# A change to a kernel

A Trainium2 kernel in Tile for eight cores. Each change is traced through the code before it is run; then its result is given, and at the end why.

## The inputs

From the reference program:

~~~python
kernel_name = 'mk_macaron_d1_jaxref_r8_5e2197'
~~~

The reference program's inputs, by name, type and shape, before any split over the cores:

~~~text
L0_attn_x: bfloat16 [2, 512, 256]
L0_attn_wq: bfloat16 [2048, 256]
L0_attn_wk: bfloat16 [512, 256]
L0_attn_wv: bfloat16 [512, 256]
L0_attn_wo: bfloat16 [256, 2048]
L0_ffn_gate_w: bfloat16 [32, 256]
L0_ffn_Wg: bfloat16 [32, 256, 96]
L0_ffn_Wu: bfloat16 [32, 256, 96]
L0_ffn_Wd: bfloat16 [32, 96, 256]
L0_ffn_cWg: bfloat16 [16, 256, 128]
L0_ffn_cWu: bfloat16 [16, 256, 128]
L0_ffn_cWd: bfloat16 [16, 128, 256]
~~~

## The kernel

This version passes the check below. Parts that the changes do not touch are left out, as marked.

~~~python
import numpy as np
from concourse import mybir, bass
from concourse.libnrt import PhysicalAddress, get_dma_mask_from_physical, logical_to_physical_core_id
from concourse.kernels.custom_comms.operand import DstId, remote_transfer
F32 = mybir.dt.float32
BF = mybir.dt.bfloat16
H = mybir.dt.float16
OP = mybir.AluOpType
ACT = mybir.ActivationFunctionType
P = 128
S = 512
D = 256
EPS = 1e-5
def input_shard_spec():
    four = ("core_b", "hbm")
    return {
        "L0_attn_x": ("core_a", None, None),
        "L0_attn_wq": (four, None),
        "L0_attn_wk": (four, None),
        "L0_attn_wv": (four, None),
        "L0_attn_wo": (None, four),
    }
def _rope_tables():
    inv = 1.0 / 10000.0 ** (np.arange(0, 128, 2, dtype=np.float32) / np.float32(128))
    fr = np.arange(S, dtype=np.float32)[:, None] * inv[None, :].astype(np.float32)
    cos = np.cos(fr).T
    sin = np.sin(fr).T
    cosT = np.concatenate([cos, cos], 0)
    sinS = np.concatenate([sin, -sin], 0)
    return cosT, sinS
def _peers(arm, n):
    lg = arm.logical
    first = lg - lg % n
    return [logical_to_physical_core_id(l, arm.node_id_4, trn_type="TRN2") for l in range(first, first + n)]
def _masks(ps, dsts, per):
    taken, out = 0, []
    for pd in dsts:
        free = get_dma_mask_from_physical(ps, pd) & ~taken
        mine = [e for e in range(16) if free >> e & 1][:per]
        assert len(mine) == per, (ps, pd, hex(free))
        m = sum(1 << e for e in mine)
        taken |= m
        out.append(m)
    return out
def _to(pd, mask, sem, src, dst):
    pa = PhysicalAddress.from_phys(pd)
    return remote_transfer(dst_ids=[DstId(rid=pa.rid, pnc=pa.pnc)], dma_engine_mask=mask, remote_sem=sem.sem, src=src, dst=dst)
def kernel(tc, ins, outs):
    nc = tc.nc
    ins = {k: v[tuple(slice(None) for _ in v.shape)] for k, v in ins.items()}
    x_in = ins["L0_attn_x"].rearrange("b s d -> (b s) d")
# ... lines 52 to 60 left out
    SEM_OUT = 4
    SYNC = mybir.DependencyInfo(mybir.DependencyClass.Sync, mybir.DependencyReason.DATA)
# ... lines 63 to 68 left out
    ):
        x4 = cp.tile([P, 4, D], BF, name="x4")
# ... lines 71 to 73 left out
        gw_sb = cp.tile([64, D], BF, name="gw_sb")
        nc.scalar.dma_start(out=gw_sb[:], in_=gate_w.unsqueeze(0).broadcast_to((2, 32, D)))
        pid = nc.sync.partition_id()
        q4 = nc.sync.snap(pid % 4)
        wg_t, wu_t, wd_t, cg_t, cu_t, cd_t = [], [], [], [], [], []
        def load_chunk(c):
            e8 = nc.sync.snap(((q4 + c) % 4) * 8)
            e4 = nc.sync.snap(((q4 + c) % 4) * 4)
            wg_t.append([wp.tile([P, 2, 4, 96], BF, name=f"wg{c}_{g}") for g in range(2)])
            wu_t.append([wp.tile([P, 2, 4, 96], BF, name=f"wu{c}_{g}") for g in range(2)])
            wd = wp.tile([P, 2, 3, D], BF, name=f"wd{c}")
            cg = wp.tile([P, 2, 4, P], BF, name=f"cg{c}")
            cu = wp.tile([P, 2, 4, P], BF, name=f"cu{c}")
            cd = wp.tile([P, 4, D], BF, name=f"cd{c}")
            wd_t.append(wd)
            cg_t.append(cg)
            cu_t.append(cu)
            cd_t.append(cd)
            for g in range(2):
                for ts, src in ((wg_t[c], Wg), (wu_t[c], Wu)):
                    yield nc.sync.dma_start(out=ts[g][:], in_=src[bass.ds(e8 + 4 * g, 4)].rearrange("e (p k) i -> p k e i", k=2))
                if g == 0:
                    yield nc.sync.dma_start(
                        out=wd[:],
                        in_=Wd[bass.ds(e8, 8)].rearrange("e i h -> (e i) h").rearrange("(g p t) h -> p g t h", g=2, p=P),
                    )
            for t, src in ((cg, cWg), (cu, cWu)):
                yield nc.sync.dma_start(out=t[:], in_=src[bass.ds(e4, 4)].rearrange("e (p k) i -> p k e i", k=2))
            yield nc.sync.dma_start(out=cd[:], in_=cWd[bass.ds(e4, 4)].rearrange("e i h -> (e i) h").rearrange("(p t) h -> p t h", p=P))
        def gated(loads, mark, n=99):
            for i, ld in enumerate(loads):
                if mark is not None:
                    tc.add_manual_dep(ld.ins, mark.ins.name, SYNC, reason="weights wait for the exchange")
                if i + 1 == n:
                    break
        gated(load_chunk(0), None)
        xb = cp.tile([P, D], BF, name="xb")
        nc.sync.dma_start(out=xb[:], in_=x_in[bass.ds(nc.sync.snap(q4 * P), P), :])
        wqkv = wp.tile([P, 6, D], BF, name="wqkv")
        nc.sync.dma_start(out=wqkv[:, 0:4], in_=wq.rearrange("(h p) d -> p h d", p=P))
        nc.sync.dma_start(out=wqkv[:, 4], in_=wk)
        nc.sync.dma_start(out=wqkv[:, 5], in_=wv)
        wo_sb = wp.tile([P, 2, S], BF, name="wo_sb")
        nc.sync.dma_start(out=wo_sb[:], in_=wo.rearrange("(k p) e -> p k e", p=P))
        cs = cp.tile([P, 2, S], H, name="cs")
        decay = cp.tile([P, 4, S], H, name="decay")
        def later_loads():
            nc.sync.dma_start(out=cs[:], in_=cs_c[:, :, :])
            nc.sync.dma_start(out=decay[:], in_=decay_c[bass.ds(q4, 1), :, :, :].rearrange("r p g s -> p (r g) s"))
            chunk1 = load_chunk(1)
            gated(chunk1, None, 4)
            return chunk1
        def expert_tiles(c):
            res = []
            for g in range(2):
                gv = wg_t[c][g][:].rearrange("p k e i -> p k (e i)").rearrange("p k (r t) -> p t k r", t=3)
                uv = wu_t[c][g][:].rearrange("p k e i -> p k (e i)").rearrange("p k (r t) -> p t k r", t=3)
                res.append([(gv[:, t], uv[:, t], wd_t[c][:, g, t, :]) for t in range(3)])
            gv = cg_t[c][:].rearrange("p k e i -> p k (e i)").rearrange("p k (r t) -> p t k r", t=4)
            uv = cu_t[c][:].rearrange("p k e i -> p k (e i)").rearrange("p k (r t) -> p t k r", t=4)
            res.append([(gv[:, t], uv[:, t], cd_t[c][:, t, :]) for t in range(4)])
            return res
        ident = cp.tile([P, P], BF, name="ident")
        nc.vector.memset(ident[:], 0.0)
        nc.gpsimd.affine_select(out=ident[:], in_=ident[:], compare_op=OP.not_equal, fill=1.0, base=0, pattern=[[-1, P]], channel_multiplier=1)
        identh = cp.tile([P, P], H, name="identh")
        nc.vector.tensor_copy(identh[:], ident[:])
        mhalf = cp.tile([P, 4], F32, name="mhalf")
        nc.vector.memset(mhalf[:], -0.5)
        zero = cp.tile([P, 1], F32, name="zero")
        nc.vector.memset(zero[:], 0.0)
        nc.scalar.activation(zero[:], zero[:], ACT.Silu)
        first8 = nc.scalar.snap((nc.scalar.partition_id() % 4) * 8)
        wz = cp.tile([P, S], H, name="wz")
        nc.vector.memset(wz[:], 0.0)
        def warm(n, tag="misc"):
            ps = pp.tile([P, S], F32, name="warm", tag=tag, bufs=2)
            for i in range(int(np.ceil(n))):
                w = min(S, int(S * (n - i)))
                nc.tensor.matmul(ps[:, :w], lhsT=wz[:, :P], rhs=wz[:, :w], start=True, stop=True)
        warm(3)
        xrT = cp.tile([P, 4, 2, P], BF, name="xrT")
        gwT = cp.tile([P, 2, 32], BF, name="gwT")
        gwTf = cp.tile([P, 2, 32], F32, name="gwTf")
        mone = cp.tile([P, P], BF, name="mone")
        nc.vector.memset(mone[:], -1.0)
        def transposed(src, dst, j, eng, idt, tag):
            tp = pp.tile([P, 2, 2, P], src.dtype, name="tp4", tag=tag, bufs=2)
            for t in range(2):
                sv = src[:, 2 * j + t].rearrange("t (p k) -> t k p", k=2)
                for k in range(2):
                    nc.tensor.transpose(tp[:, t, k, :], sv[:, k, :], idt[:])
            eng(dst[:, 2 * j : 2 * j + 2], tp[:])
        transposed(x4, xrT, 0, nc.scalar.copy, ident, "g")
        gps = pp.tile([P, 2, 64], BF, name="gps", tag="acc", bufs=2)
        gw_v = gw_sb[:].rearrange("e (p k) -> e k p", k=2)
        for k in range(2):
            nc.tensor.transpose(gps[:, k, :], gw_v[:, k, :], ident[:64, :64])
        nc.scalar.copy(gwT[:], gps[:, :, bass.ds(first8, 32)])
        warm(1.2)
        transposed(x4, xrT, 1, nc.scalar.copy, ident, "u")
        warm(0.75)
        gsp = pp.tile([P, 32], F32, name="gsp", tag="acc", bufs=2)
        for k in range(2):
            nc.tensor.matmul(gsp[:], lhsT=mone[:], rhs=gwT[:, k, :], start=k == 0, stop=k == 1)
        gneg = cp.tile([P, 32], F32, name="gneg")
        lp1 = pp.tile([P, 4, 32], F32, name="lp1", tag="misc", bufs=2)
        def logits1(j):
            for t in range(2 * j, 2 * j + 2):
                for k in range(2):
                    nc.tensor.matmul(lp1[:, t, :], lhsT=xrT[:, t, k, :], rhs=gwT[:, k, :], start=k == 0, stop=k == 1)
        logits1(0)
        identf = cp.tile([P, P], F32, name="identf")
        f_all = cp.tile([P, 4, D], H, name="f_all")
        xT_all = cp.tile([P, 4, 2, P], H, name="xT_all")
        rs_all = cp.tile([P, 4], F32, name="rs_all")
        y_all = cp.tile([P, 4, D], H, name="y_all")
        SPLIT = 128
        o_v = [cp.tile([P, 7, w], BF, name=f"o_all{j}") for j, w in enumerate((SPLIT, D - SPLIT))]
        for t in o_v:
            nc.vector.memset(t[:], 0.0)
        def ln_stats(views, mv, rs):
            n = len(views)
            st = sp.tile([P, n, 6], F32, name=f"st{n}")
            for t, v in enumerate(views):
                nc.vector.bn_stats(st[:, t, :], v)
            for t in range(n):
                nc.vector.bn_aggr(mv[:, t, :], st[:, t, :])
            nc.vector.tensor_scalar_add(rs, mv[:, :, 1], EPS)
            nc.gpsimd.tensor_tensor(rs, rs, mhalf[:, :n], OP.pow)
        def stat_tiles(name, n):
            return cp.tile([P, n, 2], F32, name="mv" + name), cp.tile([P, n], F32, name="rs" + name)
        mvA, rsA = stat_tiles("A", 4)
        mv1, rs1 = stat_tiles("B", 1)
        mv2, rs2 = stat_tiles("C", 1)
        cw_pad = {n: cp.tile([P, n, P], H, name=f"cw{n}") for n in (1, 4)}
        for t in cw_pad.values():
            nc.gpsimd.memset(t[:], 0.0)
        def routing(lp, n, cwT, mv, rs):
            lg = sp.tile([P, n, 32], F32, name=f"lg{n}")
# ... lines 214 to 218 left out
            top = sp.tile([P, n, 8], F32, name=f"top{n}")
# ... lines 220 to 222 left out
            z = sp.tile([P, n, 32], F32, name=f"z{n}")
# ... lines 224 to 228 left out
            th = sp.tile([P, n, 32], F32, name=f"th{n}")
            nc.scalar.activation(th[:], z[:], ACT.Tanh, scale=0.5)
            msk = sp.tile([P, n, 32], F32, name=f"msk{n}")
            nc.vector.tensor_tensor(msk[:], lg[:], top[:, :, 3:4].broadcast_to((P, n, 32)), OP.is_ge)
            yield
            den = sp.tile([P, n, 32], F32, name=f"den{n}")
            nc.vector.tensor_scalar(den[:], th[:], -1.0, 1.0, OP.mult, OP.add)
            ex = sp.tile([P, n, 32], F32, name=f"ex{n}")
# ... lines 237 to 240 left out
            sel = sp.tile([P, n, 32], F32, name=f"sel_w{n}")
            nc.vector.tensor_tensor(sel[:], msk[:], ex[:], OP.mult)
            sm = sp.tile([P, n], F32, name=f"sm{n}")
# ... lines 244 to 246 left out
            cwl = sp.tile([P, n, 32], F32, name=f"cwl{n}")
# ... lines 248 to 251 left out
            sms = sp.tile([P, n, 16], F32, name=f"sms{n}")
# ... lines 253 to 255 left out
            ctp = pp.tile([P, n, P], H, name=f"ctp{n}", tag="misc", bufs=2)
            for t in range(n):
                nc.tensor.transpose(ctp[:, t, :], cw_pad[n][:, t], identh[:])
            nc.vector.tensor_copy(cwT[:], ctp[:])
        def exchange(cc, sem, pieces):
            for arm in tc.SwitchCoreId([mybir.EngineType.Pool], n=128):
                dsts = _peers(arm, 4)
                me = arm.logical % 4
                ms = _masks(arm.pa.phys, dsts, 4)
                cc.remote_dma_fused([_to(pd, m, sem, *pieces(me, i)) for i, (pd, m) in enumerate(zip(dsts, ms))])
        def mark():
            t = sp.tile([1, 1], F32, name="mark", bufs=4)
            return nc.gpsimd.memset(t[:], 0.0)
        with tc.collective(
            replica_groups=[list(range(8))],
            shared_outs=[f_all[:], xT_all[:], rs_all[:], y_all[:], o_v[0][:], o_v[1][:]],
            sems=8,
        ) as cc:
            xh = sp.tile([P, 4, D], H, name="xh", bufs=1)
            for j in range(2):
                ln_stats([x4[:, 2 * j + t, :] for t in range(2)], mvA[:, 2 * j : 2 * j + 2], rsA[:, 2 * j : 2 * j + 2])
            def norm16(t):
                nc.vector.tensor_scalar(xh[:, t], x4[:, t], mvA[:, t, 0:1], rsA[:, t : t + 1], OP.subtract, OP.mult)
            xhT = cp.tile([P, 4, 2, P], H, name="xhT")
            norm16(0)
            norm16(1)
            transposed(xh, xhT, 0, nc.scalar.copy, identh, "misc")
            logits1(1)
            nc.vector.tensor_copy(gneg[:], gsp[:])
            norm16(2)
            norm16(3)
            selL = cp.tile([P, 12, 4, 32], H, name="selL")
# ... lines 288 to 291 left out
            cwT1 = cp.tile([P, 4, P], H, name="cwT1")
            acc = []
            gus, sgs = {}, {}
            def gu1(i, parts=(0, 1)):
                gv, uv, _ = tiles1[i][1]
                if 0 in parts:
                    tg, tu = ("acc", "acc") if i in (2, 5, 7) else ("g", "u")
                    gus[i] = (pp.tile([P, S], F32, name="gp1", tag=tg, bufs=2), pp.tile([P, S], F32, name="up1", tag=tu, bufs=2))
                for j in parts:
                    for k in range(2):
                        nc.tensor.matmul(gus[i][j][:], lhsT=(gv, uv)[j][:, k], rhs=xhT[:, :, k, :], start=k == 0, stop=k == 1)
            def gu1_split(i, half):
                gv, uv, _ = tiles1[i][1]
                if half == 0:
                    tg, tu = ("acc", "acc") if i == 2 else ("g", "u")
                    gus[i] = (pp.tile([P, S], F32, name="gp1", tag=tg, bufs=2), pp.tile([P, S], F32, name="up1", tag=tu, bufs=2))
                for h in (half,):
                    for ps, wv_ in zip(gus[i], (gv, uv)):
                        for k in range(2):
                            nc.tensor.matmul(
                                ps[:, h * 256 : h * 256 + 256], lhsT=wv_[:, k], rhs=xhT[:, 2 * h : 2 * h + 2, k, :],
                                start=k == 0, stop=k == 1, skip_group_check=True,
                            )
            def act1(i):
                gp, up = gus[i]
                sg = sp.tile([P, S], H, name="sg", tag="sg", bufs=6)
                nc.scalar.activation(sg[:], gp[:], ACT.Silu)
                if i in (2, 3, 4, 5, 7):
                    us = sp.tile([P, S], H, name="us", tag="us", bufs=5)
                    nc.scalar.copy(us[:], up[:])
                    up = us
                sgs[i] = (sg, up)
            def mul1(i):
                tts[i] = sp.tile([P, S], H, name="tt", tag="tt", bufs=12)
                nc.vector.tensor_tensor(tts[i][:], sgs[i][0][:], sgs[i][1][:], OP.mult)
            cwB1 = cp.tile([P, 3, S], H, name="cwB1")
            def cb1():
                for g in range(3):
                    nc.sync.dma_start(
                        out=cwB1[:, g],
                        in_=cwT1[4 * g : 4 * g + 4].rearrange("e n t -> e (n t)").unsqueeze(1).broadcast_to((4, 32, S)),
                    )
            def scaled1(i):
                aas[i] = sp.tile([P, S], H, name="aa", tag="aa", bufs=5)
                nc.vector.tensor_tensor(aas[i][:], tts[i][:], cwB1[:, tiles1[i][0]], OP.mult)
            def down1(i, ts=range(4)):
                if not acc:
                    acc.extend(pp.tile([P, 2, D], F32, name=f"acc{j}", tag=("acc", "acc", "misc")[j], bufs=2) for j in range(3))
                for t in ts:
                    nc.tensor.matmul(
                        acc[max(t - 1, 0)][:, t % 2, :], lhsT=aas[i][:, t * P : (t + 1) * P], rhs=tiles1[i][1][2],
                        start=(i == 0 and t != 1), stop=(i == 9), skip_group_check=True,
                    )
            gu1_split(0, 0)
            transposed(xh, xhT, 1, nc.scalar.copy, identh, "misc")
            gu1_split(1, 0)
            gu1_split(2, 0)
            gu1_split(0, 1)
            gu1_split(1, 1)
            rt = routing(lp1, 4, cwT1, mvA, rsA[:])
            next(rt)
            next(rt)
            nc.scalar.copy(gwTf[:], gwT[:])
            act1(0)
            gu1_split(2, 1)
# ... lines 357 to 370 left out
            act1(5)
            mul1(3)
            next(rt, None)
            gu1(6)
            act1(6)
            cb1()
            chunk1 = later_loads()
            mul1(4)
            mul1(5)
            gu1(7)
            act1(7)
            mul1(6)
            scaled1(0)
            scaled1(1)
            gu1(8)
            act1(8)
            mul1(7)
            scaled1(2)
            gu1(9)
            act1(9)
            scaled1(3)
            mul1(8)
            for i in range(3):
                down1(i)
            scaled1(4)
            mul1(9)
            wjunk = sp.tile([P, D], H, name="wjunk")
            wmean = cp.tile([P, 6], F32, name="wmean")
            for j in range(6):
                nc.scalar.activation(wjunk[:], wqkv[:, j], ACT.Copy, scale=-1.0 / D, accum_out=wmean[:, j : j + 1])
            wcen = wp.tile([P, 6, D], H, name="wcen")
            for j in range(6):
                nc.gpsimd.tensor_scalar(wcen[:, j], wqkv[:, j], wmean[:, j : j + 1], None, OP.add)
            decay23 = cp.tile([P, 4, 384], H, name="decay23")
            nc.gpsimd.tensor_copy(decay23[:, :, :256], decay[:, :, :256])
            nc.gpsimd.tensor_copy(decay23[:, :, 256:], decay[:, :, :P])
            down1(3)
            scaled1(5)
            down1(4)
            for i in range(5, 8):
                scaled1(i + 1)
                down1(i)
            scaled1(9)
            st0 = sp.tile([P, 6], F32, name="st0")
            mv0 = cp.tile([P, 2], F32, name="mv0")
            nc.vector.bn_stats(st0[:], xb[:])
            nc.vector.bn_aggr(mv0[:], st0[:])
            xbc = cp.tile([P, D], F32, name="xbc")
            nc.vector.tensor_scalar(xbc[:], xb[:], mv0[:, 0:1], None, OP.subtract)
            part = cp.tile([P, 4, D], H, name="part")
            for ts, eng in (((0, 1), nc.vector.tensor_copy), ((2,), nc.vector.tensor_copy), ((3,), nc.scalar.copy)):
                down1(8, ts)
                down1(9, ts)
                eng(part[:, ts[0] : ts[-1] + 1], acc[max(ts[0] - 1, 0)][:, ts[0] % 2 : ts[0] % 2 + len(ts)])
            exchange(cc, cc.sems[0], lambda me, i: (part[:, i, :], f_all[:, me, :]))
            x1p = pp.tile([P, D], F32, name="x1p", tag="misc", bufs=2)
            x1pT = [pp.tile([P, P], F32, name=f"x1pT{k}", tag="acc", bufs=2) for k in range(2)]
            nc.tensor.matmul(x1p[:], lhsT=identf[:], rhs=xbc[:], start=True, stop=False)
            for k in range(2):
                nc.tensor.matmul(x1pT[k][:], lhsT=xbc[:, k * P : (k + 1) * P], rhs=identf[:], start=True, stop=False)
            wqT = cp.tile([P, 2, 4, P], H, name="wqT")
            wkT = cp.tile([P, 2, P], H, name="wkT")
            wvT = cp.tile([P, 2, P], H, name="wvT")
            woT = cp.tile([P, 4, D], BF, name="woT")
            for k in range(2):
                t_ = pp.tile([P, 4, P], BF, name="wt", tag="u", bufs=2)
                for h in range(4):
                    nc.tensor.transpose(t_[:, h, :], wo_sb[:, k, h * P : (h + 1) * P], ident[:])
                (nc.vector.tensor_copy if k else nc.scalar.copy)(woT[:, :, k * P : (k + 1) * P], t_[:])
            cc.wait_inc(cc.sems[0], 16, acquire=[f_all[:]])
            xT_mine = cp.tile([P, 2, P], H, name="xT_mine")
            for k in range(2):
                for i in range(4):
                    nc.tensor.matmul(x1pT[k][:], lhsT=f_all[:, i, k * P : (k + 1) * P], rhs=identh[:], start=False, stop=i == 3)
                (nc.scalar.copy if k else nc.vector.tensor_copy)(xT_mine[:, k], x1pT[k][:])
            for i in range(4):
                nc.tensor.matmul(x1p[:], lhsT=identh[:], rhs=f_all[:, i, :], start=False, stop=i == 3)
            exchange(cc, cc.sems[1], lambda me, i: (xT_mine[:], xT_all[:, me]))
            ln_stats([x1p[:]], mv1, rs1[:])
            for k in range(2):
                t_ = pp.tile([P, 4, P], H, name="wt", tag="g", bufs=2)
                for h in range(4):
                    nc.tensor.transpose(t_[:, h, :], wcen[:, h, k * P : (k + 1) * P], identh[:])
                nc.scalar.copy(wqT[:, k], t_[:])
            t_ = pp.tile([P, 4, P], H, name="wt", tag="g", bufs=2)
            for k in range(2):
                nc.tensor.transpose(t_[:, k, :], wcen[:, 4, k * P : (k + 1) * P], identh[:])
                nc.tensor.transpose(t_[:, 2 + k, :], wcen[:, 5, k * P : (k + 1) * P], identh[:])
            exchange(cc, cc.sems[3], lambda me, i: (rs1[:], rs_all[:, me : me + 1]))
            nc.vector.tensor_copy(wkT[:], t_[:, 0:2])
            nc.vector.tensor_copy(wvT[:], t_[:, 2:4])
            x1 = cp.tile([P, D], F32, name="x1")
            nc.scalar.copy(x1[:], x1p[:])
            warm(2)
            mk = mark()
            gated(chunk1, mk)
            chunk2 = load_chunk(2)
            gated(chunk2, mk, 6)
            cc.wait_inc(cc.sems[1], 16, acquire=[xT_all[:]])
            ORDER = (
# ... lines 471 to 476 left out
            steps_ = {o[2:]: o[0] for o in ORDER}
            engs = {"V": nc.vector, "S": nc.gpsimd}
            Q_TAGS = ('acc', 'acc', 'g', 'g')
            psum, raws, m1s, m2s, rot, prs, pTs, os_ = {}, {}, {}, {}, {}, {}, {}, {}
            n_sps = [0]
            k2 = cp.tile([P, S], H, name="k2")
            v_sb = cp.tile([P, 4, P], H, name="v_sb")
            rs2_all = cp.tile([P, 4], F32, name="rs2_all")
            y_sb = cp.tile([P, 4, D], H, name="y_sb")
            def bank(key, shape, tag):
                psum[key] = pp.tile(shape, F32, name="att", tag=tag, bufs=2)
                return psum[key]
            def copy(e, out_, in_):
                {"A": nc.scalar.copy, "V": nc.vector.tensor_copy, "S": nc.gpsimd.tensor_copy}[e](out_, in_)
            def project(key, wT, tag):
                ps = bank(key, [P, S], tag)
                for k in range(2):
                    nc.tensor.matmul(ps[:], lhsT=wT[:, k], rhs=xT_all[:, :, k, :], start=k == 0, stop=k == 1)
            def rope(e, x, st):
                eng = engs[e]
                if st in "slh" and x not in m2s:
                    m2s[x] = sp.tile([P, S], H, name="m2", tag="aa", bufs=5)
                if st == "c":
                    m1s[x] = sp.tile([P, S], H, name="m1", tag="sg", bufs=6)
                    src = psum["Pk2"] if x == "k" else raws[x]
                    eng.tensor_tensor(m1s[x][:], src[:], cs[:, 0, :], OP.mult)
                elif st == "s":
                    eng.tensor_tensor(m2s[x][:], raws[x][:], cs[:, 1, :], OP.mult)
                elif st == "l":
                    eng.tensor_tensor(m2s[x][0:64], raws[x][64:128], cs[64:128, 1, :], OP.mult)
                elif st == "h":
                    eng.tensor_tensor(m2s[x][64:128], raws[x][0:64], cs[0:64, 1, :], OP.mult)
                else:
                    rot[x] = sp.tile([P, S], H, name="roped", bufs=4)
                    eng.tensor_tensor(rot[x][:], m1s[x][:], m2s[x][:], OP.add)
            WIDTH = (S, 384, 384)
# ... lines 513 to 527 left out
            def mask(e, h, b):
                n = f"{h}{b}"
                w = WIDTH[b]
                src = prs.get(n, psum["S" + n])
                pT = sp.tile([P, S], H, name="pT", tag="tt", bufs=12)
                engs[e].tensor_tensor(pT[:, :w], src[:, :w], (decay23 if b == 2 else decay)[:, h, :w], OP.mult)
                if b < 2:
                    pTs[h, b] = pT[:, :w]
                else:
                    pTs[h, 2], pTs[h, 3] = pT[:, :256], pT[:, 256:384]
            def values(h, b):
                for c in (2, 3) if b == 2 else (b,):
                    for j in range(1 if h < 3 else 2):
# ... lines 541 to 549 left out
                        )
            def out_proj(h, ts, key, tag):
                if h == 0:
                    bank(key, [P, 2, D], tag)
                for t in ts:
                    nc.tensor.matmul(
                        psum[key][:, t % 2, :], lhsT=os_[h][:, t * P : (t + 1) * P], rhs=woT[:, h, :],
                        start=(h == 0 and t != 1), stop=h == 3, skip_group_check=True,
                    )
            def run(e, n):
                kind, x = n[0], n[1:]
                if n == "Pk":
                    project("Pk", wkT, "g")
                elif n == "Pk2":
                    project("Pk2", wkT, "u")
                elif n == "Pv":
                    vps = bank("Pv", [P, 4, P], "misc")
                    for c in range(4):
                        for k in range(2):
                            nc.tensor.matmul(vps[:, c, :], lhsT=xT_all[:, c, k, :], rhs=wvT[:, k, :], start=k == 0, stop=k == 1)
                elif n == "rs2":
                    cc.wait_inc(cc.sems[3], 16, acquire=[rs_all[:]])
                    nc.vector.scalar_tensor_tensor(rs2_all[:], rs_all[:], 64.0, rs_all[:], OP.mult, OP.mult)
                elif kind == "P":
                    project(n, wqT[:, :, int(x[1]), :], Q_TAGS[int(x[1])])
                elif kind == "R":
                    key = x if x == "k" else int(x)
                    raws[key] = sp.tile([P, S], H, name="raw", tag="us", bufs=5)
                    copy(e, raws[key][:], psum["Pk" if x == "k" else "Pq" + x][:])
                elif n == "k2a":
                    copy(e, k2[0:64], rot["k"][64:128])
                elif n == "k2b":
                    copy(e, k2[64:128], rot["k"][0:64])
# ... lines 583 to 589 left out
                elif kind == "Q":
                    w = WIDTH[int(x[1])]
                    prs[x] = sp.tile([P, S], H, name="praw", bufs=5)
# ... lines 593 to 597 left out
                elif kind == "O":
                    h, j = int(x[0]), x[1:]
                    if h not in os_:
                        os_[h] = sp.tile([P, S], H, name="oT", bufs=4)
# ... lines 602 to 606 left out
                else:
                    t = int(x)
                    src = psum["Y" + "aabc"[t]][:, t % 2]
                    if e == "A":
                        nc.scalar.activation(y_sb[:, t], src, ACT.Copy, scale=rs_all[:, t : t + 1])
                    else:
                        nc.vector.tensor_scalar(y_sb[:, t], src, rs_all[:, t : t + 1], None, OP.mult)
            for o in ORDER:
                run(o[0], o[2:])
            exchange(cc, cc.sems[2], lambda me, i: (y_sb[:, i, :], y_all[:, me, :]))
            mk = mark()
            gated(chunk2, mk)
            gated(load_chunk(3), mk)
            x2p = pp.tile([P, D], F32, name="x2p", tag="misc", bufs=2)
            x2pT = pp.tile([P, 2, P], F32, name="x2pT", tag="acc", bufs=2)
            x1v = x1[:].rearrange("t (p k) -> t k p", k=2)
            yv = y_all[:].rearrange("t r (p k) -> t r k p", k=2)
            nc.tensor.matmul(x2p[:], lhsT=identf[:], rhs=x1[:], start=True, stop=False)
            for k in range(2):
                nc.tensor.matmul(x2pT[:, k], lhsT=x1v[:, k], rhs=identf[:], start=k == 0, stop=False, skip_group_check=True)
            warm(6)
            cc.wait_inc(cc.sems[2], 16, acquire=[y_all[:]])
            for i in range(4):
                nc.tensor.matmul(x2p[:], lhsT=identh[:], rhs=y_all[:, i, :], start=False, stop=i == 3)
            for k in range(2):
                for i in range(4):
                    nc.tensor.matmul(x2pT[:, k], lhsT=yv[:, i, k], rhs=identh[:], start=False, stop=i == 3, skip_group_check=True)
            xTf = cp.tile([P, 2, P], F32, name="xTf")
            nc.scalar.copy(xTf[:], x2pT[:])
            ln_stats([x2p[:]], mv2, rs2[:])
            x2c = cp.tile([P, D], H, name="x2c")
            nc.vector.tensor_scalar(x2c[:], x2p[:], mv2[:, 0, 0:1], None, OP.subtract)
            x2 = cp.tile([P, D], F32, name="x2")
            nc.scalar.activation(x2[:], x2p[:], ACT.Identity, bias=mv0[:, 0:1])
            dg = cp.tile([P, P], H, name="dg")
            nc.vector.tensor_scalar(dg[:], identh[:], rs2[:, 0:1], None, OP.mult)
            warm(2)
            lp2 = pp.tile([P, 1, 32], F32, name="lp2", tag="misc", bufs=2)
            for k in range(2):
                nc.tensor.matmul(lp2[:, 0, :], lhsT=xTf[:, k, :], rhs=gwTf[:, k, :], start=k == 0, stop=k == 1)
            warm(2, "acc")
            xT2 = cp.tile([P, 2, P], H, name="xT2")
            x2v = x2c[:].rearrange("t (p k) -> t k p", k=2)
            for k in range(2):
                tp = pp.tile([P, P], F32, name=f"tpn{k}", tag="gu"[k], bufs=2)
                nc.tensor.matmul(tp[:], lhsT=x2v[:, k, :], rhs=dg[:], start=True, stop=True)
                (nc.scalar.copy if k else nc.vector.tensor_copy)(xT2[:, k], tp[:])
            tiles2 = [(c, g, grp) for c in range(4) for g, grp in enumerate(expert_tiles(c))]
            tt2, gu2s = {}, {}
            cwB2 = cp.tile([P, 12, P], H, name="cwB2")
            acc2 = []
            def gu2(i):
                c, g, grp = tiles2[i]
                nt = len(grp)
                tg, tu = ("acc", "acc") if i in (2, 5, 8) else ("g", "u")
                gp = pp.tile([P, 4, P], F32, name="gp2", tag=tg, bufs=2)
                up = pp.tile([P, 4, P], F32, name="up2", tag=tu, bufs=2)
                for ps, j in ((gp, 0), (up, 1)):
                    for t in range(nt):
                        for k in range(2):
                            nc.tensor.matmul(ps[:, t, :], lhsT=grp[t][j][:, k], rhs=xT2[:, k, :], start=k == 0, stop=k == 1)
                gu2s[i] = (gp, up, nt)
            def ew2a(i):
                gp, up, nt = gu2s[i]
                sg = sp.tile([P, 4, P], H, name="sg", tag="sg", bufs=6)
                nc.scalar.activation(sg[:, :nt], gp[:, :nt], ACT.Silu)
                if i in (2, 4, 5, 6, 8):
                    us = sp.tile([P, 4, P], H, name="us", tag="us", bufs=5)
                    nc.scalar.copy(us[:, :nt], up[:, :nt])
                    up = us
                gu2s[i] = (sg, up, nt)
            def ew2b(i):
                sg, up, nt = gu2s[i]
                tt2[i] = sp.tile([P, 4, P], H, name="tt", tag="tt", bufs=12)
                nc.vector.tensor_tensor(tt2[i][:, :nt], sg[:, :nt], up[:, :nt], OP.mult)
            def cb2(q):
                cb = pp.tile([P, 4, P], F32, name="cb2", tag="misc", bufs=2)
                for j in range(4):
                    nc.tensor.matmul(cb[:, j], lhsT=selL[:, q * 4 + j].rearrange("p e i -> p (e i)"), rhs=cwT2[:, 0, :], start=True, stop=True)
                nc.scalar.copy(cwB2[:, q * 4 : q * 4 + 4], cb[:])
            def scaled2(i, eng=nc.vector):
                c, g, grp = tiles2[i]
                nt = len(grp)
                aas[i] = tt2[i]
                eng.tensor_tensor(aas[i][:, :nt], tt2[i][:, :nt], cwB2[:, i : i + 1, :].broadcast_to((P, nt, P)), OP.mult)
            def down2(i, half):
                c, g, grp = tiles2[i]
                nt = len(grp)
                if not acc2:
                    acc2.extend(pp.tile([P, w], F32, name=f"acc2{j}", tag="acc", bufs=2) for j, w in enumerate((SPLIT, D - SPLIT)))
                for t in range(nt):
                    nc.tensor.matmul(
                        acc2[half][:], lhsT=aas[i][:, t, :], rhs=grp[t][2][:, (0, SPLIT)[half] : (SPLIT, D)[half]],
                        start=(i == 0 and t == 0), stop=(i == 11 and t == nt - 1),
                    )
# ... lines 702 to 709 left out
            cwT2 = cp.tile([P, 1, P], H, name="cwT2")
# ... lines 711 to 778 left out
            x3 = [cp.tile([P, w], BF, name=f"x3{j}") for j, w in enumerate((SPLIT, D - SPLIT))]
# ... lines 780 to 783 left out
            for j in range(2):
# ... lines 785 to 791 left out
                nc.scalar.dma_start(out=out_v[j][:, 0], in_=x3[j][:])
                cc.wait_inc(cc.sems[SEM_OUT + 2 * j], 24, acquire=[o_v[j][:, 0:3]])
                nc.sync.dma_start(out=out_v[j][:, 1:4], in_=o_v[j][:, 0:3])
                cc.wait_inc(cc.sems[SEM_OUT + 2 * j + 1], 32, acquire=[o_v[j][:, 3:7]])
                nc.scalar.dma_start(out=out_v[j][:, 4:8], in_=o_v[j][:, 3:7])
~~~

## The check

Each version is built for the chip and then run in the instruction-level simulator with its race detector on. The run must end, and the outputs must be finite and agree with the reference within bounds. A version can fail by a data race, a semaphore race, a deadlock, NaN or inf, wrong values, a read of memory that it has not written, or a refusal by the build. The simulator fills memory that was never written with NaN and refuses most reads of bytes that still belong to an earlier tile. Tile gives a tile its slot at its first write; tiles of one tag take their slots in the order in which the code first writes them, while other ready work may be reordered; a deadlock over slots is found when the kernel is built. The race detector takes semaphore waits and drains, with what follows from them, as order. Queue order serves between TensorE's matmuls and transposes, except in the row-tile case below; on another engine it does not order a compute instruction's write after an earlier compute instruction's read, whatever the distance. It also counts as data races, when nothing orders them, two engines on one PSUM bank and 32-partition quadrant, reads included; two matmuls from different row tiles of one tiling mode into one bank and quadrant; and two Pool instructions in which different Q7 cores both read or both write the same 16 partitions, the cores being counted from each operand's start partition. A wait on an engine's compute instruction covers its earlier compute instructions. Most reads of SBUF or PSUM bytes last written under another tensor's name are refused, padding included.

## Change 1, to the kernel above

~~~diff
--- before.py
+++ after.py
@@ -107,8 +107,6 @@
                 if i + 1 == n:
                     break
         gated(load_chunk(0), None)
-        xb = cp.tile([P, D], BF, name="xb")
-        nc.sync.dma_start(out=xb[:], in_=x_in[bass.ds(nc.sync.snap(q4 * P), P), :])
         wqkv = wp.tile([P, 6, D], BF, name="wqkv")
         nc.sync.dma_start(out=wqkv[:, 0:4], in_=wq.rearrange("(h p) d -> p h d", p=P))
         nc.sync.dma_start(out=wqkv[:, 4], in_=wk)
@@ -121,7 +119,7 @@
             nc.sync.dma_start(out=cs[:], in_=cs_c[:, :, :])
             nc.sync.dma_start(out=decay[:], in_=decay_c[bass.ds(q4, 1), :, :, :].rearrange("r p g s -> p (r g) s"))
             chunk1 = load_chunk(1)
-            gated(chunk1, None, 4)
+            gated(chunk1, None, 2)
             return chunk1
         def expert_tiles(c):
             res = []
@@ -151,27 +149,28 @@
             for i in range(int(np.ceil(n))):
                 w = min(S, int(S * (n - i)))
                 nc.tensor.matmul(ps[:, :w], lhsT=wz[:, :P], rhs=wz[:, :w], start=True, stop=True)
+        own = nc.tensor.snap((nc.tensor.partition_id() % 4) * P)
         warm(3)
-        xrT = cp.tile([P, 4, 2, P], BF, name="xrT")
+        xrT = cp.tile([P, 2, 4, P], BF, name="xrT")
         gwT = cp.tile([P, 2, 32], BF, name="gwT")
         gwTf = cp.tile([P, 2, 32], F32, name="gwTf")
         mone = cp.tile([P, P], BF, name="mone")
         nc.vector.memset(mone[:], -1.0)
-        def transposed(src, dst, j, eng, idt, tag):
+        def transposed(src, dst, j, eng, idt, tag, paired=True):
             tp = pp.tile([P, 2, 2, P], src.dtype, name="tp4", tag=tag, bufs=2)
             for t in range(2):
-                sv = src[:, 2 * j + t].rearrange("t (p k) -> t k p", k=2)
+                sv = src[:, 2 * j + t].rearrange("t (p k) -> t k p" if paired else "t (k p) -> t k p", k=2)
                 for k in range(2):
-                    nc.tensor.transpose(tp[:, t, k, :], sv[:, k, :], idt[:])
-            eng(dst[:, 2 * j : 2 * j + 2], tp[:])
-        transposed(x4, xrT, 0, nc.scalar.copy, ident, "g")
+                    nc.tensor.transpose(tp[:, t, k, :] if paired else tp[:, k, t, :], sv[:, k, :], idt[:])
+            eng(dst[:, 2 * j : 2 * j + 2] if paired else dst[:, :, 2 * j : 2 * j + 2], tp[:])
+        transposed(x4, xrT, 0, nc.scalar.copy, ident, "g", False)
         gps = pp.tile([P, 2, 64], BF, name="gps", tag="acc", bufs=2)
-        gw_v = gw_sb[:].rearrange("e (p k) -> e k p", k=2)
+        gw_v = gw_sb[:].rearrange("e (k p) -> e k p", k=2)
         for k in range(2):
             nc.tensor.transpose(gps[:, k, :], gw_v[:, k, :], ident[:64, :64])
         nc.scalar.copy(gwT[:], gps[:, :, bass.ds(first8, 32)])
         warm(1.2)
-        transposed(x4, xrT, 1, nc.scalar.copy, ident, "u")
+        transposed(x4, xrT, 1, nc.scalar.copy, ident, "u", False)
         warm(0.75)
         gsp = pp.tile([P, 32], F32, name="gsp", tag="acc", bufs=2)
         for k in range(2):
@@ -181,11 +180,11 @@
         def logits1(j):
             for t in range(2 * j, 2 * j + 2):
                 for k in range(2):
-                    nc.tensor.matmul(lp1[:, t, :], lhsT=xrT[:, t, k, :], rhs=gwT[:, k, :], start=k == 0, stop=k == 1)
+                    nc.tensor.matmul(lp1[:, t, :], lhsT=xrT[:, k, t, :], rhs=gwT[:, k, :], start=k == 0, stop=k == 1)
         logits1(0)
         identf = cp.tile([P, P], F32, name="identf")
-        f_all = cp.tile([P, 4, D], H, name="f_all")
-        xT_all = cp.tile([P, 4, 2, P], H, name="xT_all")
+        f_all = cp.tile([P, 4, 2, S], H, name="f_all")
+        xT_all = cp.tile([P, 2, S], H, name="xT_all")
         rs_all = cp.tile([P, 4], F32, name="rs_all")
         y_all = cp.tile([P, 4, D], H, name="y_all")
         SPLIT = 128
@@ -268,8 +267,8 @@
             return nc.gpsimd.memset(t[:], 0.0)
         with tc.collective(
             replica_groups=[list(range(8))],
-            shared_outs=[f_all[:], xT_all[:], rs_all[:], y_all[:], o_v[0][:], o_v[1][:]],
-            sems=8,
+            shared_outs=[f_all[:], rs_all[:], y_all[:], o_v[0][:], o_v[1][:]],
+            sems=9,
         ) as cc:
             xh = sp.tile([P, 4, D], H, name="xh", bufs=1)
             for j in range(2):
@@ -331,16 +330,16 @@
                         out=cwB1[:, g],
                         in_=cwT1[4 * g : 4 * g + 4].rearrange("e n t -> e (n t)").unsqueeze(1).broadcast_to((4, 32, S)),
                     )
-            def scaled1(i):
-                aas[i] = sp.tile([P, S], H, name="aa", tag="aa", bufs=5)
-                nc.vector.tensor_tensor(aas[i][:], tts[i][:], cwB1[:, tiles1[i][0]], OP.mult)
-            def down1(i, ts=range(4)):
+            def scaled1(i, eng=nc.vector):
+                aas[i] = tts[i]
+                eng.tensor_tensor(aas[i][:], tts[i][:], cwB1[:, tiles1[i][0]], OP.mult)
+            def down1(i, j):
                 if not acc:
-                    acc.extend(pp.tile([P, 2, D], F32, name=f"acc{j}", tag=("acc", "acc", "misc")[j], bufs=2) for j in range(3))
-                for t in ts:
+                    acc.extend(pp.tile([P, w], F32, name=f"acc{n}", tag=t, bufs=2) for n, (w, t) in enumerate(((S, "acc"), (256, "acc"), (256, "misc"))))
+                for o, k in ((0, 0), (256, 1)) if j == 0 else ((0, j - 1),):
                     nc.tensor.matmul(
-                        acc[max(t - 1, 0)][:, t % 2, :], lhsT=aas[i][:, t * P : (t + 1) * P], rhs=tiles1[i][1][2],
-                        start=(i == 0 and t != 1), stop=(i == 9), skip_group_check=True,
+                        acc[j][:, o : o + 256], lhsT=tiles1[i][1][2][:, k * P : (k + 1) * P], rhs=aas[i][:, 256 * min(j, 1) :][:, :256],
+                        start=(i == 0 and o == 0), stop=(i == 9), skip_group_check=True,
                     )
             gu1_split(0, 0)
             transposed(xh, xhT, 1, nc.scalar.copy, identh, "misc")
@@ -381,92 +380,109 @@
             act1(7)
             mul1(6)
             scaled1(0)
-            scaled1(1)
+            scaled1(1, nc.gpsimd)
             gu1(8)
             act1(8)
             mul1(7)
             scaled1(2)
+            scaled1(4, nc.gpsimd)
             gu1(9)
             act1(9)
+            mul1(8)
             scaled1(3)
-            mul1(8)
-            for i in range(3):
-                down1(i)
-            scaled1(4)
+            scaled1(6, nc.gpsimd)
             mul1(9)
+            for i in (5, 7, 8, 9):
+                scaled1(i)
+            for i, j in ((0, 0), (2, 0), (1, 0), (0, 1), (3, 0), (2, 1), (5, 0), (4, 0), (7, 0), (8, 0), (6, 0), (9, 0)):
+                down1(i, j)
             wjunk = sp.tile([P, D], H, name="wjunk")
             wmean = cp.tile([P, 6], F32, name="wmean")
+            wcen = wp.tile([P, 6, D], H, name="wcen")
             for j in range(6):
                 nc.scalar.activation(wjunk[:], wqkv[:, j], ACT.Copy, scale=-1.0 / D, accum_out=wmean[:, j : j + 1])
-            wcen = wp.tile([P, 6, D], H, name="wcen")
-            for j in range(6):
-                nc.gpsimd.tensor_scalar(wcen[:, j], wqkv[:, j], wmean[:, j : j + 1], None, OP.add)
-            decay23 = cp.tile([P, 4, 384], H, name="decay23")
-            nc.gpsimd.tensor_copy(decay23[:, :, :256], decay[:, :, :256])
-            nc.gpsimd.tensor_copy(decay23[:, :, 256:], decay[:, :, :P])
-            down1(3)
-            scaled1(5)
-            down1(4)
-            for i in range(5, 8):
-                scaled1(i + 1)
-                down1(i)
-            scaled1(9)
-            st0 = sp.tile([P, 6], F32, name="st0")
-            mv0 = cp.tile([P, 2], F32, name="mv0")
-            nc.vector.bn_stats(st0[:], xb[:])
-            nc.vector.bn_aggr(mv0[:], st0[:])
-            xbc = cp.tile([P, D], F32, name="xbc")
-            nc.vector.tensor_scalar(xbc[:], xb[:], mv0[:, 0:1], None, OP.subtract)
-            part = cp.tile([P, 4, D], H, name="part")
-            for ts, eng in (((0, 1), nc.vector.tensor_copy), ((2,), nc.vector.tensor_copy), ((3,), nc.scalar.copy)):
-                down1(8, ts)
-                down1(9, ts)
-                eng(part[:, ts[0] : ts[-1] + 1], acc[max(ts[0] - 1, 0)][:, ts[0] % 2 : ts[0] % 2 + len(ts)])
-            exchange(cc, cc.sems[0], lambda me, i: (part[:, i, :], f_all[:, me, :]))
-            x1p = pp.tile([P, D], F32, name="x1p", tag="misc", bufs=2)
-            x1pT = [pp.tile([P, P], F32, name=f"x1pT{k}", tag="acc", bufs=2) for k in range(2)]
-            nc.tensor.matmul(x1p[:], lhsT=identf[:], rhs=xbc[:], start=True, stop=False)
-            for k in range(2):
-                nc.tensor.matmul(x1pT[k][:], lhsT=xbc[:, k * P : (k + 1) * P], rhs=identf[:], start=True, stop=False)
+            def centred(js):
+                for j in js:
+                    nc.vector.tensor_scalar(wcen[:, j], wqkv[:, j], wmean[:, j : j + 1], None, OP.add)
+            part = cp.tile([P, 2, S], H, name="part")
+            def partial(j):
+                if j == 0:
+                    o, xv, a = part[:, :, :256], xrT[:, :, 0:2].rearrange("p k t c -> p k (t c)"), acc[0][:].rearrange("p (k c) -> p k c", k=2)
+                else:
+                    o, xv, a = part[:, j - 1, 256:], xrT[:, j - 1, 2:4].rearrange("p t c -> p (t c)"), acc[j][:]
+                nc.vector.scalar_tensor_tensor(o, xv, 0.25, a, OP.mult, OP.add)
+            def piece(v, j):
+                return v[:, :, :256] if j == 0 else v[:, j - 1, 256:]
+            F_SEMS = (0, 1, 8)
+            def give(j):
+                exchange(cc, cc.sems[F_SEMS[j]], lambda me, i: (piece(part, j), piece(f_all[:, me], j)))
+            def take(j):
+                cc.wait_inc(cc.sems[F_SEMS[j]], 16, acquire=[f_all[:, :, :, :256] if j == 0 else f_all[:, :, j - 1, 256:]])
+            partial(0)
+            give(0)
+            centred((4, 5))
+            for i in (1, 3, 5, 4, 7, 8, 6, 9):
+                down1(i, 1)
+            partial(1)
+            give(1)
+            centred(range(4))
+            for i in range(10):
+                down1(i, 2)
+            partial(2)
+            give(2)
+            mk = mark()
+            gated(chunk1, mk, 3)
             wqT = cp.tile([P, 2, 4, P], H, name="wqT")
             wkT = cp.tile([P, 2, P], H, name="wkT")
             wvT = cp.tile([P, 2, P], H, name="wvT")
             woT = cp.tile([P, 4, D], BF, name="woT")
+            t_ = pp.tile([P, 4, P], H, name="wt", tag="u", bufs=2)
             for k in range(2):
-                t_ = pp.tile([P, 4, P], BF, name="wt", tag="u", bufs=2)
-                for h in range(4):
-                    nc.tensor.transpose(t_[:, h, :], wo_sb[:, k, h * P : (h + 1) * P], ident[:])
-                (nc.vector.tensor_copy if k else nc.scalar.copy)(woT[:, :, k * P : (k + 1) * P], t_[:])
-            cc.wait_inc(cc.sems[0], 16, acquire=[f_all[:]])
-            xT_mine = cp.tile([P, 2, P], H, name="xT_mine")
-            for k in range(2):
-                for i in range(4):
-                    nc.tensor.matmul(x1pT[k][:], lhsT=f_all[:, i, k * P : (k + 1) * P], rhs=identh[:], start=False, stop=i == 3)
-                (nc.scalar.copy if k else nc.vector.tensor_copy)(xT_mine[:, k], x1pT[k][:])
-            for i in range(4):
-                nc.tensor.matmul(x1p[:], lhsT=identh[:], rhs=f_all[:, i, :], start=False, stop=i == 3)
-            exchange(cc, cc.sems[1], lambda me, i: (xT_mine[:], xT_all[:, me]))
-            ln_stats([x1p[:]], mv1, rs1[:])
+                nc.tensor.transpose(t_[:, k, :], wcen[:, 4, k * P : (k + 1) * P], identh[:])
+                nc.tensor.transpose(t_[:, 2 + k, :], wcen[:, 5, k * P : (k + 1) * P], identh[:])
+            nc.vector.tensor_copy(wkT[:], t_[:, 0:2])
+            nc.vector.tensor_copy(wvT[:], t_[:, 2:4])
             for k in range(2):
                 t_ = pp.tile([P, 4, P], H, name="wt", tag="g", bufs=2)
                 for h in range(4):
                     nc.tensor.transpose(t_[:, h, :], wcen[:, h, k * P : (k + 1) * P], identh[:])
                 nc.scalar.copy(wqT[:, k], t_[:])
-            t_ = pp.tile([P, 4, P], H, name="wt", tag="g", bufs=2)
             for k in range(2):
-                nc.tensor.transpose(t_[:, k, :], wcen[:, 4, k * P : (k + 1) * P], identh[:])
-                nc.tensor.transpose(t_[:, 2 + k, :], wcen[:, 5, k * P : (k + 1) * P], identh[:])
+                t_ = pp.tile([P, 4, P], BF, name="wt", tag="u", bufs=2)
+                for h in range(4):
+                    nc.tensor.transpose(t_[:, h, :], wo_sb[:, k, h * P : (h + 1) * P], ident[:])
+                nc.scalar.copy(woT[:, :, k * P : (k + 1) * P], t_[:])
+            decay23 = cp.tile([P, 4, 384], H, name="decay23")
+            nc.gpsimd.tensor_copy(decay23[:, :, :256], decay[:, :, :256])
+            nc.gpsimd.tensor_copy(decay23[:, :, 256:], decay[:, :, :P])
+            take(0)
+            xs = pp.tile([P, 2, 256], F32, name="xs", tag="g", bufs=2)
+            for k in range(2):
+                for i in range(4):
+                    nc.tensor.matmul(xs[:, k], lhsT=identh[:], rhs=f_all[:, i, k, :256], start=i == 0, stop=i == 3, skip_group_check=True)
+            nc.scalar.copy(xT_all[:, :, :256], xs[:])
+            for j in (1, 2):
+                take(j)
+                f = [f_all[:, i, j - 1, 256:] for i in range(4)]
+                a, b = (sp.tile([P, 256], H, name="fsum", bufs=4) for _ in range(2))
+                nc.vector.tensor_tensor(a[:], f[0], f[1], OP.add)
+                nc.vector.tensor_tensor(b[:], f[2], f[3], OP.add)
+                nc.vector.tensor_tensor(xT_all[:, j - 1, 256:], a[:], b[:], OP.add)
+            x1p = pp.tile([P, D], F32, name="x1p", tag="misc", bufs=2)
+            for k in range(2):
+                for i in range(4):
+                    nc.tensor.matmul(
+                        x1p[:, k * P : (k + 1) * P], lhsT=f_all[:, i, k, bass.ds(own, P)], rhs=identh[:],
+                        start=k == 0 and i == 0, stop=i == 3, skip_group_check=True,
+                    )
+            ln_stats([x1p[:]], mv1, rs1[:])
             exchange(cc, cc.sems[3], lambda me, i: (rs1[:], rs_all[:, me : me + 1]))
-            nc.vector.tensor_copy(wkT[:], t_[:, 0:2])
-            nc.vector.tensor_copy(wvT[:], t_[:, 2:4])
             x1 = cp.tile([P, D], F32, name="x1")
             nc.scalar.copy(x1[:], x1p[:])
-            warm(2)
             mk = mark()
             gated(chunk1, mk)
             chunk2 = load_chunk(2)
             gated(chunk2, mk, 6)
-            cc.wait_inc(cc.sems[1], 16, acquire=[xT_all[:]])
             ORDER = (
                 "P.Pq1 P.Pk2 A.R1 P.Pq0 V.kc S.1h P.Pk A.R0 V.1l P.Pv V.1c A.Rk S.0s V.rs2 P.Pq2 V.1+ A.v0 V.kh P.Pq3 V.kl A.R2 S.0c V.k+ "
                 "A.R3 V.k2a P.S11 A.k2b V.3l P.S12 S.2s P.S10 V.M11 A.Q12 P.S00 A.v1 V.M10 P.S01 A.v2 S.2c A.v3 P.S02 V.3c A.Q01 V.M12 "
@@ -491,7 +507,7 @@
             def project(key, wT, tag):
                 ps = bank(key, [P, S], tag)
                 for k in range(2):
-                    nc.tensor.matmul(ps[:], lhsT=wT[:, k], rhs=xT_all[:, :, k, :], start=k == 0, stop=k == 1)
+                    nc.tensor.matmul(ps[:], lhsT=wT[:, k], rhs=xT_all[:, k, :], start=k == 0, stop=k == 1)
             def rope(e, x, st):
                 eng = engs[e]
                 if st in "slh" and x not in m2s:
@@ -566,7 +582,7 @@
                     vps = bank("Pv", [P, 4, P], "misc")
                     for c in range(4):
                         for k in range(2):
-                            nc.tensor.matmul(vps[:, c, :], lhsT=xT_all[:, c, k, :], rhs=wvT[:, k, :], start=k == 0, stop=k == 1)
+                            nc.tensor.matmul(vps[:, c, :], lhsT=xT_all[:, k, c * P : (c + 1) * P], rhs=wvT[:, k, :], start=k == 0, stop=k == 1)
                 elif n == "rs2":
                     cc.wait_inc(cc.sems[3], 16, acquire=[rs_all[:]])
                     nc.vector.scalar_tensor_tensor(rs2_all[:], rs_all[:], 64.0, rs_all[:], OP.mult, OP.mult)
@@ -619,8 +635,8 @@
             gated(load_chunk(3), mk)
             x2p = pp.tile([P, D], F32, name="x2p", tag="misc", bufs=2)
             x2pT = pp.tile([P, 2, P], F32, name="x2pT", tag="acc", bufs=2)
-            x1v = x1[:].rearrange("t (p k) -> t k p", k=2)
-            yv = y_all[:].rearrange("t r (p k) -> t r k p", k=2)
+            x1v = x1[:].rearrange("t (k p) -> t k p", k=2)
+            yv = y_all[:].rearrange("t r (k p) -> t r k p", k=2)
             nc.tensor.matmul(x2p[:], lhsT=identf[:], rhs=x1[:], start=True, stop=False)
             for k in range(2):
                 nc.tensor.matmul(x2pT[:, k], lhsT=x1v[:, k], rhs=identf[:], start=k == 0, stop=False, skip_group_check=True)
@@ -637,7 +653,7 @@
             x2c = cp.tile([P, D], H, name="x2c")
             nc.vector.tensor_scalar(x2c[:], x2p[:], mv2[:, 0, 0:1], None, OP.subtract)
             x2 = cp.tile([P, D], F32, name="x2")
-            nc.scalar.activation(x2[:], x2p[:], ACT.Identity, bias=mv0[:, 0:1])
+            nc.scalar.copy(x2[:], x2p[:])
             dg = cp.tile([P, P], H, name="dg")
             nc.vector.tensor_scalar(dg[:], identh[:], rs2[:, 0:1], None, OP.mult)
             warm(2)
~~~

### Trace

1. The diff, in order.
   - `xb` and its load go. `later_loads` issues 2 gated loads, not 4.
   - `own` is a TensorE register. `xrT` becomes [P, 2, 4, P]. `transposed` gains `paired`; `gw_v` is split (k p); `logits1` is reindexed.
   - `f_all` becomes [P, 4, 2, S]; `xT_all` becomes local [P, 2, S]; `sems=9`.
   - `scaled1` works in place, sometimes on Pool. `down1` writes transposed sums into `acc` (tags acc, acc, misc).
   - The first exchange becomes three pieces (sems 0, 1, 8) of 0.25·x plus partial. The `xT_mine` exchange, `xbc`, `x1pT`, `mv0` and `st0` go.
   - Weight transposes move (tags u, g, g, u, u). `xs` (g), `fsum` and `x1p` (misc) build x1. `warm(2)` goes and a `mark` is added.
   - `project`, `Pv`, `x1v`, `yv` and `x2` are adapted.

2. Router layout. With `paired=False`, `tp[:, k, t, :]` receives d = 128k + p, and `dst[:, :, 2j:2j+2]` has shape [P, 2, 2, P], matching `tp`. `gw_v` is also (k p), so `lhsT=xrT[:, k, t, :]` meets the same d in `gwT[:, k]`. `gsp` sums over all d, so the permutation does not affect it. The later user of `gwTf` is `lp2`, fed by `x1v` and `yv`, both now (k p). `xhT` and `xT2` remain (p k) for the expert weights, whose loads are untouched. All four pairs agree.

3. Down projection. For j=0 the trips are (o=0, k=0) and (256, 1); for j=1, (0, 0); for j=2, (0, 1). lhsT is `wd[:, k*128:...]`, a [128, 128] block; rhs is 256 tokens from 0, or from 256 when j>0. Output rows are d within half k. Is every tile summed? j=0 runs 0,2,1,3,5,4,7,8,6,9. j=1 runs 0,2, then 1,3,5,4,7,8,6,9. j=2 runs 0..9. Each has ten, begins with 0 and ends with 9, so `start` and `stop` fall correctly.

4. Written bits in `acc[0]`. The first matmul has start and clears the 2 KiB bank's bits. The second, at column 256 without start, finds clear bits and overwrites, as the Trainium skill's PSUM page states. No later start hits that bank. `acc[1]` and `acc[2]` have own banks. In `x1p`, start holds only at k=0, i=0, so columns 128.. overwrite first and then add. In `xs`, k=1 restarts the bank, but the k=0 sum is finished by then and only bits are cleared, not data.

5. In-place scaling. `aas[i] = tts[i]` holds one of 12 "tt" buffers for ten tiles. Pool takes 1, 4 and 6, each after its `mul1`; Vector takes 0, 2, 3, 5, 7, 8, 9, the last four after `mul1(9)`. All operands are SBUF, which Pool can access, and every start partition is 0. Could a down read an unscaled tile? All downs are traced after all scalings, so Tile orders the read after the write.

6. PSUM slots. "acc" sees gus 7's pair, then acc0, acc1; gus 7 is freed by `act1(7)`, which copies `us`. "u" sees 0,1,3,4,6,8,9 and then three `wt`; the first `wt` needs `up8`, freed by `mul1(8)`, traced earlier. "g" sees two `wt` and then `xs`, whose slot is freed by a ScalarE copy. acc2 and `x1p` share misc with two slots. acc2 is freed by `partial(2)`, traced earlier. No slot waits on a later instruction.

7. `partial`. For j=0: out [P,2,256], `xv` [P,2,256] after merging (t c), `a` [P,512] viewed as [P,2,256]. For j=1, 2 all are [P,256]. One input is PSUM, the other SBUF, which Vector permits; output is SBUF fp16.

8. Exchange semaphores. `exchange` sends to four peers with four engines each, so a receiver gets 4 senders × 4 = 16, the count waited for in the unchanged exchanges. Sems 0, 1 and 8 are each used once; 3 and 2 serve rs and y; `SEM_OUT` uses 4 to 7. Index 8 fits `sems=9`. Can one piece's increments meet another's wait? No, the three are distinct. Each sender writes `f_all[:, me]`, so the rows are disjoint, and `f_all` remains in `shared_outs`. `xT_all` is no longer remotely written, and its removal from the list fits.

9. Coverage of `f_all` reads. `xs` reads [:, i, k, :256] after `take(0)`. The sums read [:, i, j-1, 256:] after `take(j)`. `x1p` reads `bass.ds(own, P)` with own in 0, 128, 256, 384: at most 512, in bounds. All three takes precede it, and together they acquire the whole tensor. Whether Tile treats a register offset as covering the full range is builder behaviour; `gps[:, :, bass.ds(first8, 32)]` already relies on a register offset, on another engine. `own` is computed on TensorE, the engine that uses it.

10. Values. Four pieces of 0.25·x plus partial sum to x plus the expert sum, formerly `xbc` plus that sum. The mean now remains in x1. Does that hurt? `wcen` has its row mean removed, so attention is unaffected; LN 2 uses `x2p` statistics; `x2` drops the bias that restored the mean. The fp16 rounding of 0.25·x is new, about 2^-12 relative per piece; a shift in second routing is possible but small.

11. `xT_all` writes and readers. ScalarE writes columns :256 for both k; Vector writes 256: for k=0 (j=1) and k=1 (j=2). All 1024 columns are written. `project` reads [:, k, :] and `Pv` reads [:, k, 128c:]; `wcen` transposes use k·128 slices, so d agrees. `fsum` needs four tiles and has four buffers.

12. Removed names and loads. `mv0`, `xbc` and `xb` have no printed users left. chunk1 yields eight loads, taken 2+3+3; the generator survives the `break` because the variable holds it. The new mark waits on Pool work that needs nothing from the sync queue at or behind the gated loads, so no cycle with the sync queue appears. Three printed marks fit four buffers. `wcen` moves to Vector, with an fp32 [P,1] scalar written earlier by ScalarE.

13. Space. `f_all` grows by 6 KiB and `fsum` adds 2 KiB per partition, while `xb`, `xbc` and `xT_mine` are freed. The weights for four chunks are 60 KiB, and the visible total stays below the roughly 208 KiB usable.

14. Weighing. Nothing found fails on the printed lines. The riskiest access is the TensorE read at `own` of remotely written `f_all`, closed by `take(0)` and the loop `take(j)` before it. Residual doubts are the strided remote piece, the register-offset stationary operand and fp16 rounding before routing. The forecast is a pass.

Verdict before the run: it passes the check (chance of passing: 80 in 100).

### Result

The version was refused by the build.

~~~text
AssertionError: expected contiguous dims after the partition dim: ap=[[1024, 128], [512, 2], [1, 256]]
~~~

## Trying a fix

The message prints one access pattern, which a remote transfer refuses because its dims after the partition dim leave gaps. Its partition step of 1024 elements is the row of `part`, [P, 2, S]; a row of `f_all` has 4096. So it is the source `piece(part, 0)`, which is `v[:, :, :256]`: two runs of 256 elements, 512 apart, where contiguous ones would be 256 apart. The destination `f_all[:, me]` cut by the same `piece` has the same gap. The change set this off with the `j == 0` form of `piece`; pieces 1 and 2 have a single run. Step 14 only doubted the strided piece. The repair has to send one run per transfer. Two exchanges, one per k, with a semaphore each do that and leave the layout, hence the single-register slice at `own`, alone. The other printed exchanges are contiguous.

~~~diff
--- before.py
+++ after.py
@@ -269,5 +269,5 @@
             replica_groups=[list(range(8))],
             shared_outs=[f_all[:], rs_all[:], y_all[:], o_v[0][:], o_v[1][:]],
-            sems=9,
+            sems=10,
         ) as cc:
             xh = sp.tile([P, 4, D], H, name="xh", bufs=1)
@@ -412,11 +412,13 @@
                     o, xv, a = part[:, j - 1, 256:], xrT[:, j - 1, 2:4].rearrange("p t c -> p (t c)"), acc[j][:]
                 nc.vector.scalar_tensor_tensor(o, xv, 0.25, a, OP.mult, OP.add)
-            def piece(v, j):
-                return v[:, :, :256] if j == 0 else v[:, j - 1, 256:]
-            F_SEMS = (0, 1, 8)
+            def piece(v, k, o):
+                return v[:, k, o : o + 256]
+            PIECES = (((0, 0, 0), (9, 1, 0)), ((1, 0, 256),), ((8, 1, 256),))
             def give(j):
-                exchange(cc, cc.sems[F_SEMS[j]], lambda me, i: (piece(part, j), piece(f_all[:, me], j)))
+                for s, k, o in PIECES[j]:
+                    exchange(cc, cc.sems[s], lambda me, i: (piece(part, k, o), piece(f_all[:, me], k, o)))
             def take(j):
-                cc.wait_inc(cc.sems[F_SEMS[j]], 16, acquire=[f_all[:, :, :, :256] if j == 0 else f_all[:, :, j - 1, 256:]])
+                for s, k, o in PIECES[j]:
+                    cc.wait_inc(cc.sems[s], 16, acquire=[f_all[:, :, k, o : o + 256]])
             partial(0)
             give(0)
~~~

Every transfer of `part` now has one run of 256 elements on both sides. Each of the semaphores 0, 9, 1 and 8 receives 4 × 4 = 16 and is used once, and the four acquired regions cover `f_all`. No buffer grows. The new risk is the tenth semaphore; older ones that the refusal may have hidden are the stationary slice at `own`, slot order and fp16 rounding before the second routing. A pass is more likely than not. Chance of passing: 70 in 100.

The patched version passed the check.

The run confirms that one run of 256 elements per transfer satisfies the build, that ten semaphores fit, and that `own`, the slots and the rounding hid no second fault within the check; the patched version was not run on a chip. The patch cures the fault for the check and adds no order. It gives up the single send of piece 0, now two exchanges with two semaphores. The printed code shows no further place to mend.

## Why change 1 failed

The rule that decides the case is the one in the message: the dims after the partition dim of an SBUF operand in these `cc.remote_dma_fused` transfers have to be contiguous. The assertion names no call. The patched version, however, keeps the same kind of slice on a VectorE input, `xrT[:, :, 0:2]`, on a VectorE output, `part[:, :, :256]`, and on a ScalarE output, `xT_all[:, :, :256]`; it changes only the sends, their waits and the number of semaphores, and it builds. Before the change, each printed send was one run per partition.

On a chip. The build refuses this version, so no program exists and nothing reaches a chip.

The trace in hindsight. Step 8 fell short. It examined counts, slots and disjoint rows of `exchange(cc, cc.sems[F_SEMS[j]], lambda me, i: (piece(part, j), piece(f_all[:, me], j)))`, but never wrote out the access pattern of the sent bytes. Step 14 named "the strided remote piece" as a residual doubt and left it unworked.

The printed code held a hint, though not the rule. The printed sends of the earlier kernel are `part[:, i, :]`, `xT_mine[:]`, `rs1[:]` and `y_sb[:, i, :]`. Their destinations are single runs too, `xT_all[:, me]` being 2·128 adjacent elements. `v[:, :, :256]` on a [P, 2, 512] tile was the first printed one that is not.

Step 7 found the same slice legal for VectorE, which the patched version bears out; that says nothing about a remote transfer.

To carry over. When a change sends part of an SBUF tile through `cc.remote_dma_fused` as here, write out each operand's [step, count] pairs after the partition dim and check that they form one contiguous run, as this message demands; a slice that a compute instruction accepts may be refused there.
